# A change to a kernel

A Trainium2 kernel in Tile for eight cores. Each change is traced through the code before it is run; then its result is given, and at the end why.

## The inputs

From the reference program:

~~~python
kernel_name = 'mk_conv_preact_d2_conv_nchw64_8ecc4f'
_drawn_inputs = setup_float32
def setup_float32(seed: int = 0):
    np.random.seed(seed)
    _w = jnp.asarray
    def _rec_inputs():
        import jax
        import jax.numpy as jnp
        _gk = jax.random.key(0)
        x = -0.000125 + 0.9999 * jax.random.normal(jax.random.fold_in(_gk, 1), (8, 64, 256, 256), jnp.float32)
        return x
    x = _rec_inputs()
    def _L0_conv_setup():
        import jax, jax.numpy as jnp
        import numpy as np
        from jax import lax
        KERNEL = 3
        STRIDE = 1
        PADDING = 1
        DILATION = 1
        key = jax.random.key(0)
        k1, k2, k3, k4, k5 = jax.random.split(key, 5)
        B, C, H, W = (8, 64, 256, 256)
        x = jax.random.normal(k1, (B, C, H, W), dtype=jnp.float32)
        depthwise_weights = jax.random.normal(k2, (C, 1, KERNEL, KERNEL), dtype=jnp.float32)
        pointwise_weights = jax.random.normal(k3, (C, C, 1, 1), dtype=jnp.float32)
        attention_weights = jax.random.normal(k4, (C, C), dtype=jnp.float32)
        global_attention_weight = jax.random.normal(k5, (C, C), dtype=jnp.float32)
        return {'x': x, 'depthwise_weights': depthwise_weights, 'pointwise_weights': pointwise_weights, 'attention_weights': attention_weights, 'global_attention_weight': global_attention_weight}
    _L0_conv_all = _L0_conv_setup()
    _L0_conv_in = {k: v for k, v in _L0_conv_all.items() if k in ('depthwise_weights', 'pointwise_weights', 'attention_weights', 'global_attention_weight', )}
    del _L0_conv_all
    def _L1_conv_setup():
        import jax, jax.numpy as jnp
        import numpy as np
        from jax import lax
        B, CIN, COUT, K, H, W = (32, 64, 64, 3, 160, 160)
        STRIDE, PAD = (1, 1)
        key = jax.random.key(0)
        kx, kw = jax.random.split(key)
        x = jax.random.normal(kx, (B, CIN, H, W), dtype=jnp.float32)
        fan_in, fan_out = (CIN * K * K, COUT * K * K)
        std = float(np.sqrt(2.0 / (fan_in + fan_out)))
        w = jax.random.normal(kw, (COUT, CIN, K, K), dtype=jnp.float32) * std
        return {'x': x, 'w': w}
    _L1_conv_all = _L1_conv_setup()
    _L1_conv_in = {k: v for k, v in _L1_conv_all.items() if k in ('w', )}
    del _L1_conv_all
    return {
        "x": x,
        "L0_conv_depthwise_weights": _L0_conv_in["depthwise_weights"],
        "L0_conv_pointwise_weights": _L0_conv_in["pointwise_weights"],
        "L0_conv_attention_weights": _L0_conv_in["attention_weights"],
        "L0_conv_global_attention_weight": _L0_conv_in["global_attention_weight"],
        "L1_conv_w": _L1_conv_in["w"],
    }
def setup_float32(seed=0):
    import zlib
    import numpy as np
    out = dict(_drawn_inputs(seed))
    spreads = {}
    factors = {}
    for name, (base, spread) in spreads.items():
        noise = np.random.default_rng([zlib.crc32(name.encode()), seed]).standard_normal(out[name].shape)
        drawn = base * np.exp(spread * noise) if base else spread * noise
        out[name] = jnp.asarray(drawn.astype(out[name].dtype))
    for name, factor in factors.items():
        out[name] = (out[name] * factor).astype(out[name].dtype)
    return out
def setup_inputs():
    return {k: jnp.asarray(v).astype(jnp.bfloat16) for k, v in setup_float32(0).items()}
~~~

## The kernel

This version passes the check below.

~~~python
from contextlib import ExitStack
import numpy as np
from concourse import mybir
import concourse.bass as bass
from concourse.libnrt import PhysicalAddress, logical_to_physical_core_id
from concourse.kernels.custom_comms.operand import get_peer_info
BF = mybir.dt.bfloat16
F16 = mybir.dt.float16
F32 = mybir.dt.float32
ET = mybir.EngineType
ALU = mybir.AluOpType
ACT = mybir.ActivationFunctionType
AX = mybir.AxisListType
NPIX = 65536
U = 4
ALL8 = [list(range(8))]
def input_shard_spec():
    return {}
def _peer(arm):
    base = arm.logical - arm.logical % 8
    dst = PhysicalAddress.from_phys(logical_to_physical_core_id(base, arm.node_id_4))
    return get_peer_info(PhysicalAddress.from_phys(int(arm) % 128), dst)
def _const_table():
    t = np.zeros((128, 470), np.float32)
    p = np.arange(128)
    t[p, p] = 1.0
    t[:, 128:256] = (p[:, None] // 2 == p[None, :] // 2) * (0.5 / NPIX)
    t[:64, 342:470] = (p[:64, None] // 2 == (p[None, :] % 64) // 2) * 0.5
    sel = np.zeros((10, 11), np.float32)
    for ky in range(3):
        for kx in range(3):
            k = ky * 3 + kx
            sel[0, k] = 1
            if ky == 0:
                sel[5, k] = -1
            if ky == 2:
                sel[4, k] = -1
            if kx == 0:
                sel[3, k] = -1
            if kx == 2:
                sel[2, k] = -1
            if ky != 1 and kx != 1:
                sel[{(0, 0): 9, (0, 2): 8, (2, 0): 7, (2, 2): 6}[(ky, kx)], k] = 1
            t[:, 256 + k] = (256 - (ky != 1)) * (256 - (kx != 1)) / NPIX
    sel[0, 9] = 1
    sel[1, 10] = 1
    t[:64, 265] = 1
    t[64:, 266] = 1
    t[:80, 267:278] = np.tile(sel, (8, 1))
    t[p, 278 + p % 64] = 1
    return t
def _core_table():
    t = np.zeros((8, 128, 10), np.float32)
    for r in range(8):
        t[r, :, 0] = t[r, :, 2] = t[r, :, 3] = r == 0
        t[r, :, 1] = t[r, :, 4] = t[r, :, 5] = r == 7
        t[r, :, 6] = r != 0
        t[r, :, 7] = r != 7
        t[r, :, 8] = 1
        t[r, :, 9] = 1
        if r == 0:
            t[r, :64, 8] = 0
        if r == 7:
            t[r, 64:, 9] = 0
    return t
def kernel(tc, ins, outs):
    nc = tc.nc
    x, out = ins["x"], outs[0]
    ctab = nc.inline_tensor(_const_table(), name="ctab")
    mtab = nc.inline_tensor(_core_table(), name="mtab")
    pid = nc.sync.partition_id()
    row0 = nc.sync.snap(pid * 32)
    rtop = nc.sync.snap(((pid + 7) & 7) * 32 + 30)
    rbot = nc.sync.snap(((pid + 1) & 7) * 32)
    pid_a = nc.scalar.partition_id()
    dep = mybir.DependencyInfo(mybir.DependencyClass.Sync, mybir.DependencyReason.DATA)
    with (
        tc.sbuf_pool(name="keep", bufs=1) as kp,
        tc.sbuf_pool(name="small", bufs=2) as sp,
        tc.sbuf_pool(name="sgn", bufs=2) as gp,
        tc.sbuf_pool(name="x1p", bufs=3) as x1p,
        tc.sbuf_pool(name="op", bufs=3) as op,
        tc.psum_pool(name="ps1", bufs=2) as ps1,
        tc.psum_pool(name="ps2", bufs=2) as ps2,
        ExitStack() as stack,
        tc.manual_schedule(engines={ET.PE, ET.Activation, ET.DVE, ET.SP}),
    ):
        def small_ps(name):
            return ps1.tile([128, 2, 512], F32, name=name, tag="c1")
        X = [kp.tile([128, 36, 256], BF, name=f"x{u}") for u in range(U)]
        def load_x(u, chunks):
            xb = x[2 * u:2 * u + 2].rearrange("b c y w -> (b c) y w")
            n = 32 // chunks
            ld = []
            for c in range(chunks):
                ld.append(nc.sync.dma_start(out=X[u][:, 2 + n * c:2 + n * c + n, :], in_=xb[:, bass.ds(row0 + n * c, n), :]))
            ld.append(nc.sync.dma_start(out=X[u][:, 0:2, :], in_=xb[:, bass.ds(rtop, 2), :]))
            ld.append(nc.sync.dma_start(out=X[u][:, 34:36, :], in_=xb[:, bass.ds(rbot, 2), :]))
            return ld
        CT = kp.tile([128, 470], F32, name="CT")
        MK = kp.tile([128, 10], F32, name="MK")
        junk_v = kp.tile([128, 2048], BF, name="junk_v")
        junk_a = kp.tile([128, 2048], BF, name="junk_a")
        W1 = kp.tile([128, 9, 64], F16, name="W1")
        W2 = kp.tile([128, 9, 64], F16, name="W2")
        ID16 = kp.tile([128, 64], F16, name="ID16")
        WC32 = kp.tile([128, 64], F32, name="WC32")
        wp_cm = tc.sbuf_pool(name="setup", bufs=1)
        wp = wp_cm.__enter__()
        AG = wp.tile([64, 2, 64], BF, name="AG")
        PB = wp.tile([64, 64], BF, name="PB")
        DWB = wp.tile([128, 9], BF, name="DWB")
        WB = wp.tile([64, 576], BF, name="WB")
        warm = wp.tile([1, 1], F32, name="warm")
        nc.gpsimd.memset(warm[:], 0.0)
        nc.scalar.dma_start(out=AG[:, 0, :], in_=ins["L0_conv_attention_weights"][:, :])
        nc.scalar.dma_start(out=AG[:, 1, :], in_=ins["L0_conv_global_attention_weight"][:, :])
        nc.scalar.dma_start(out=PB[:], in_=ins["L0_conv_pointwise_weights"].rearrange("k c a b -> k (c a b)"))
        nc.scalar.activation(out=warm[:], in_=warm[:], func=ACT.Exp)
        dwv = ins["L0_conv_depthwise_weights"].rearrange("c o a b -> c (o a b)")
        nc.sync.dma_start(out=CT[:], in_=ctab[:, :])
        load_x(0, 4)
        nc.sync.dma_start(out=MK[:], in_=mtab[bass.ds(pid, 1), :, :].rearrange("o p f -> (o p) f"))
        nc.sync.dma_start(out=DWB[0:64, :], in_=dwv)
        nc.sync.dma_start(out=DWB[64:128, :], in_=dwv)
        nc.sync.dma_start(out=WB[:], in_=ins["L1_conv_w"].rearrange("o i a b -> o (i a b)"))
        ident = CT[:, 0:128]
        PM = CT[:, 128:256]
        NCNT = CT[:, 256:265]
        HM = CT[:, 265:267]
        SEL = CT[0:80, 267:278]
        IDUP = CT[:, 278:342]
        PM64 = CT[0:64, 342:470]
        P = {}
        def stats_chunk(u, c):
            if c == 0:
                P[u] = (sp.tile([128, 2, 4], F32, name="part"), sp.tile([128, 10], F32, name="ST"))
            part, ST = P[u]
            xu = X[u]
            xc = xu[:, 2 + 8 * c:10 + 8 * c, :].rearrange("p y w -> p (y w)")
            nc.vector.tensor_scalar(out=junk_v[:], in0=xc, scalar1=1.0, scalar2=0.0, op0=ALU.mult, op1=ALU.add,
                                    accum_out=part[:, 0, c:c + 1])
            nc.scalar.activation(out=junk_a[:], in_=xc, func=ACT.Square, accum_out=part[:, 1, c:c + 1])
            if c == 3:
                nc.vector.tensor_reduce(out=ST[:, 4:6], in_=xu[:, 2:34:31, :], op=ALU.add, axis=AX.X)
                nc.vector.tensor_reduce(out=ST[:, 2:4], in_=xu[:, 2:34, 0:256:255].rearrange("p y w -> p w y"), op=ALU.add, axis=AX.X)
                nc.vector.tensor_copy(out=ST[:, 6:10].rearrange("p (a b) -> p a b", a=2), in_=xu[:, 2:34:31, 0:256:255])
        def stats_close(u):
            part, ST = P[u]
            nc.vector.tensor_tensor(out=ST[:, 4:10], in0=ST[:, 4:10], in1=MK[:, 0:6], op=ALU.mult)
            nc.vector.tensor_reduce(out=ST[:, 0:2], in_=part[:], op=ALU.add, axis=AX.X)
        def stats_send(u):
            ST = P.pop(u)[1]
            pt = small_ps("pt")
            nc.tensor.matmul(pt[0:10, 0, 0:128], lhsT=ST[:], rhs=ident, start=True, stop=True)
            mine = kp.tile([10, 128], F32, name="mine", tag="mine")
            done = nc.vector.tensor_copy(out=mine[:], in_=pt[0:10, 0, 0:128])
            every = sp.tile([80, 128], F32, name="every")
            with tc.collective(replica_groups=ALL8, shared_outs=[every[:]], sems=1, alternate_barrier_sems=True) as cc:
                (recv,) = cc.sems
                inc = cc.remote_dma_broadcast_einops(every[:], mine[:], remote_sem=recv, repeat="R p f -> S (R p) f")
                cc.wait_inc(recv, inc, acquire=[every[:]])
            return every, done
        def weights1():
            SM = wp.tile([64, 2, 64], F32, name="SM")
            mx = wp.tile([64, 2], F32, name="mx")
            ssum = wp.tile([64, 2], F32, name="ssum")
            nc.vector.tensor_reduce(out=mx[:], in_=AG[:], op=ALU.max, axis=AX.X, negate=True)
            for i in range(2):
                nc.scalar.activation(out=SM[:, i, :], in_=AG[:, i, :], func=ACT.Exp, bias=mx[:, i:i + 1], accum_out=ssum[:, i:i + 1])
            PF = wp.tile([64, 64], F32, name="PF")
            nc.gpsimd.tensor_copy(out=PF[:], in_=PB[:])
            rs = wp.tile([64, 2], F32, name="rs")
            nc.vector.reciprocal(out=rs[:], in_=ssum[:])
            for i in range(2):
                nc.gpsimd.tensor_scalar(out=SM[:, i, :], in0=SM[:, i, :], scalar1=rs[:, i:i + 1], scalar2=None, op0=ALU.mult)
            pa = small_ps("pa")
            nc.tensor.matmul(pa[0:64, 0, 0:64], lhsT=PF[:], rhs=ident[0:64, 0:64], start=True, stop=True)
            nc.tensor.matmul(pa[0:64, 1, 0:64], lhsT=SM[:, 1, :], rhs=ident[0:64, 0:64], start=True, stop=True)
            yield
            PT = wp.tile([64, 64], F32, name="PT")
            GT = wp.tile([64, 64], F32, name="GT")
            nc.vector.tensor_copy(out=PT[:], in_=pa[0:64, 0, 0:64])
            nc.vector.tensor_copy(out=GT[:], in_=pa[0:64, 1, 0:64])
            pb = small_ps("pb")
            nc.tensor.matmul(pb[0:64, 0, 0:64], lhsT=PT[:], rhs=SM[:, 0, :], start=True, stop=True)
            yield
            UD = wp.tile([64, 2, 64], F32, name="UD")
            for i in range(2):
                nc.vector.tensor_copy(out=UD[:, i, :], in_=pb[0:64, 0, 0:64])
            nc.tensor.matmul(pb[:, 1, 0:64], lhsT=UD[:].rearrange("p a b -> p (a b)"), rhs=GT[:], start=True, stop=True)
            yield
            MT = wp.tile([128, 64], F32, name="MT")
            nc.vector.tensor_copy(out=MT[:], in_=pb[:, 1, 0:64])
            DW = wp.tile([128, 9], F32, name="DW")
            nc.gpsimd.tensor_copy(out=DW[:], in_=DWB[:])
            nc.gpsimd.tensor_scalar(out=WC32[:], in0=MT[:], scalar1=DW[:, 4:5], scalar2=None, op0=ALU.mult)
            for k in range(9):
                nc.gpsimd.tensor_scalar(out=W1[:, k, :], in0=MT[:], scalar1=DW[:, k:k + 1], scalar2=None, op0=ALU.mult)
            nc.gpsimd.tensor_copy(out=ID16[:], in_=IDUP)
        def weights2():
            AB = wp.tile([64, 576], F32, name="AB")
            WS = wp.tile([64, 576], F32, name="WS")
            ms = wp.tile([64, 1], F32, name="ms")
            nc.vector.tensor_scalar(out=AB[:], in0=WB[:], scalar1=-1.0, scalar2=1.0, op0=ALU.max, op1=ALU.min)
            nc.scalar.activation(out=WS[:], in_=AB[:], func=ACT.Sign)
            nc.vector.tensor_reduce(out=ms[:], in_=AB[:], op=ALU.add, axis=AX.X, apply_absolute_value=True)
            nc.vector.tensor_scalar(out=ms[:], in0=ms[:], scalar1=1.0 / 576, scalar2=None, op0=ALU.mult)
            BWD = wp.tile([64, 9, 2, 64], F16, name="BWD")
            wsv = WS[:].rearrange("p (i k) -> p k i", k=9)
            for h in range(2):
                nc.gpsimd.tensor_scalar(out=BWD[:, :, h, :], in0=wsv, scalar1=ms[:], scalar2=None, op0=ALU.mult)
            pw = small_ps("pw")
            for k in range(9):
                nc.tensor.matmul(pw[:, k // 8, (k % 8) * 64:(k % 8) * 64 + 64],
                                 lhsT=BWD[:, k].rearrange("p a b -> p (a b)"), rhs=ID16[0:64, :], start=True, stop=True)
            nc.scalar.copy(out=W2[:, 0:8, :].rearrange("p k c -> p (k c)"), in_=pw[:, 0, :])
            nc.scalar.copy(out=W2[:, 8, :], in_=pw[:, 1, 0:64])
        def prep(u, every):
            pg = small_ps("pg")
            nc.tensor.matmul(pg[:, 0, 0:11], lhsT=every[:], rhs=SEL, start=True, stop=True)
            S = sp.tile([128, 11], F32, name="S")
            nc.vector.tensor_copy(out=S[:], in_=pg[:, 0, 0:11])
            yield
            pm = small_ps("pm")
            nc.tensor.matmul(pm[:, 0, 0:2], lhsT=PM, rhs=S[:, 9:11], start=True, stop=True)
            C = sp.tile([128, 12], F32, name="C")
            m, e2, v, std, r_, nb = (C[:, i:i + 1] for i in range(6))
            rt, nbt, rb, nbb = (C[:, i:i + 1] for i in range(6, 10))
            nc.vector.tensor_copy(out=C[:, 0:2], in_=pm[:, 0, 0:2])
            nc.vector.tensor_tensor(out=v, in0=m, in1=m, op=ALU.mult)
            nc.vector.tensor_tensor(out=v, in0=e2, in1=v, op=ALU.subtract)
            nc.vector.tensor_scalar(out=v, in0=v, scalar1=0.0, scalar2=1e-5, op0=ALU.max, op1=ALU.add)
            nc.scalar.activation(out=std, in_=v, func=ACT.Sqrt)
            nc.vector.reciprocal(out=r_, in_=std)
            nc.vector.scalar_tensor_tensor(out=nb, in0=m, scalar=-1.0, in1=r_, op0=ALU.mult, op1=ALU.mult)
            nc.vector.tensor_scalar(out=C[:, 6:8], in0=C[:, 4:6], scalar1=MK[:, 6:7], scalar2=None, op0=ALU.mult)
            WCT = sp.tile([128, 64], F16, name="WCT")
            NT = sp.tile([128, 3, 2], F32, name="NT")
            K[u] = dict(WCT=WCT, NT=NT, m=m)
            def norm(a, b, s, t):
                v_ = X[u][:, a:b, :].rearrange("p y w -> p (y w)")
                nc.vector.tensor_scalar(out=v_.bitcast(F16), in0=v_, scalar1=s, scalar2=t, op0=ALU.mult, op1=ALU.add)
            norm(0, 2, rt, nbt)
            norm(2, 5, r_, nb)
            nc.vector.scalar_tensor_tensor(out=WCT[:], in0=IDUP, scalar=std, in1=WC32[:], op0=ALU.mult, op1=ALU.add)
            norm(17, 21, r_, nb)
            T = sp.tile([128, 9], F32, name="T")
            TM = sp.tile([128, 2, 9, 2], F32, name="TM")
            TH = sp.tile([128, 9, 2, 2], F16, name="TH")
            T2 = sp.tile([64, 2], F32, name="T2")
            nc.vector.tensor_scalar(out=T[:], in0=NCNT, scalar1=nb, scalar2=None, op0=ALU.mult)
            nc.vector.tensor_scalar(out=S[:, 0:9], in0=S[:, 0:9], scalar1=r_, scalar2=1.0 / NPIX, op0=ALU.mult, op1=ALU.mult)
            nc.vector.tensor_tensor(out=T[:], in0=S[:, 0:9], in1=T[:], op=ALU.add)
            for h in range(2):
                nc.vector.tensor_scalar(out=TM[:, 0, :, h], in0=T[:], scalar1=HM[:, h:h + 1], scalar2=None, op0=ALU.mult)
            nc.vector.tensor_copy(out=TH[:, :, 0, :], in_=TM[:, 0])
            nc.vector.tensor_tensor(out=TM[:, 1], in0=TM[:, 0], in1=TH[:, :, 0, :], op=ALU.subtract)
            nc.vector.tensor_copy(out=TH[:, :, 1, :], in_=TM[:, 1])
            yield
            pth = small_ps("pth")
            for k in range(9):
                nc.tensor.matmul(pth[0:64, 0, 0:4], lhsT=W1[:, k, :], rhs=TH[:, k].rearrange("p a b -> p (a b)"), start=(k == 0), stop=(k == 8))
            nc.vector.tensor_reduce(out=T2[:], in_=pth[0:64, 0, 0:4].rearrange("p (a b) -> p b a", a=2), op=ALU.add, axis=AX.X, negate=True)
            norm(5, 8, r_, nb)
            norm(21, 24, r_, nb)
            yield
            pq = small_ps("pq")
            nc.tensor.matmul(pq[:, 0, 0:2], lhsT=PM64, rhs=T2[:], start=True, stop=True)
            nc.vector.tensor_copy(out=NT[:, 0, :], in_=pq[:, 0, 0:2])
            nc.vector.tensor_scalar(out=NT[:, 1, :], in0=NT[:, 0, :], scalar1=MK[:, 8:9], scalar2=None, op0=ALU.mult)
            nc.vector.tensor_scalar(out=NT[:, 2, :], in0=NT[:, 0, :], scalar1=MK[:, 9:10], scalar2=None, op0=ALU.mult)
            nc.vector.tensor_scalar(out=C[:, 8:10], in0=C[:, 4:6], scalar1=MK[:, 7:8], scalar2=None, op0=ALU.mult)
            norm(34, 36, rb, nbb)
            norm(14, 17, r_, nb)
            norm(31, 34, r_, nb)
            yield
            norm(8, 14, r_, nb)
            norm(24, 31, r_, nb)
            yield
        TAPS = [(1, 1), (0, 1), (2, 1), (0, 0), (1, 0), (2, 0), (0, 2), (1, 2), (2, 2)]
        OC = [slice(1, 256), slice(0, 256), slice(0, 255)]
        IC = [slice(0, 255), slice(0, 256), slice(1, 256)]
        SS = {}
        X1 = {}
        K = {}
        PS = {}
        def conv1_mm(u, i):
            if i == 1:
                SS[u] = gp.tile([128, 2, 18, 256], BF, name="SS")
            p = PS[u, i] = ps1.tile([128, 2, 512], F32, name="pc1", tag="c1")
            pv = p[:].rearrange("p b (y w) -> p b y w", w=256)
            xn = X[u][:].bitcast(F16)
            for t, (ky, kx) in enumerate(TAPS):
                wt = K[u]["WCT"] if (ky, kx) == (1, 1) else W1[:, ky * 3 + kx, :]
                for rg in (0, 64):
                    for cg in (0, 64):
                        b = cg // 4 + ky
                        rows = slice(b, b + 18, 17) if i == 0 else slice(b + 2 * i - 1, b + 2 * i + 1)
                        nc.tensor.matmul(pv[cg:cg + 64, rg // 64, :, OC[kx]], lhsT=wt[rg:rg + 64, :],
                                         rhs=xn[rg:rg + 64, rows, IC[kx]], start=(t == 0), stop=(t == 8))
        def conv1_ev(u, i):
            pv = PS.pop((u, i))[:].rearrange("p b (y w) -> p b y w", w=256)
            NT = K[u]["NT"]
            for b in range(2):
                if i == 0:
                    for e, q in ((1, 0), (2, 17)):
                        nc.scalar.activation(out=SS[u][:, b, q, :], in_=pv[:, b, e - 1, :], func=ACT.Sign,
                                             scale=MK[:, 7 + e:8 + e], bias=NT[:, e, b:b + 1])
                else:
                    nc.scalar.activation(out=SS[u][:, b, 2 * i - 1:2 * i + 1, :], in_=pv[:, b], func=ACT.Sign,
                                         bias=NT[:, 0, b:b + 1])
            if i:
                X1[u, i] = x1p.tile([128, 2, 2, 256], BF, name="X1")
                nc.vector.tensor_copy(out=X1[u, i][:], in_=pv)
        def conv1(u, i):
            conv1_mm(u, i)
            conv1_ev(u, i)
        def conv2(u, j, O):
            p = ps2.tile([128, 2, 512], F32, name="pc2")
            pv = p[:].rearrange("p b (y w) -> p b y w", w=256)
            for t, (ky, kx) in enumerate(TAPS):
                for rg in (0, 64):
                    for cg in (0, 64):
                        nc.tensor.matmul(pv[cg:cg + 64, rg // 64, :, OC[kx]], lhsT=W2[rg:rg + 64, ky * 3 + kx, :],
                                         rhs=SS[u][rg:rg + 64, cg // 64, 2 * j + ky:2 * j + ky + 2, IC[kx]],
                                         start=(t == 0), stop=False)
            for rg in (0, 64):
                for cg in (0, 64):
                    nc.tensor.matmul(pv[cg:cg + 64, rg // 64], lhsT=ID16[rg:rg + 64, :],
                                     rhs=X1[u, j + 1][rg:rg + 64, cg // 64], start=False, stop=True)
            if j % 2 == 0:
                nc.scalar.activation(out=O[:], in_=pv, func=ACT.Identity, bias=K[u]["m"])
            else:
                nc.vector.tensor_scalar(out=O[:], in0=pv, scalar1=K[u]["m"], scalar2=None, op0=ALU.add)
        def ship(u, j, O):
            land = lp.tile([128, 7, 2, 2, 256], BF, name="land")
            ob = out[2 * u:2 * u + 2].rearrange("b c (g y) w -> (b c) g y w", g=16)[:, :, 2 * j:2 * j + 2, :]
            with tc.collective(replica_groups=ALL8, shared_outs=[land[:]], sems=1, stream=f"ship{j % 3}", alternate_barrier_sems=True) as cc:
                (recv,) = cc.sems
                for arm in tc.SwitchCoreId([ET.Pool, ET.SP], n=256):
                    r = arm.logical % 8
                    if r == 0:
                        nc.sync.dma_start(out=ob[:, 0:2], in_=O[:])
                        cc.wait_entry_barrier(synchronizes=[land[:]])
                        cc.wait_inc(recv, 3 * 16 + 4 * 8, acquire=[land[:]])
                        nc.sync.dma_start(out=ob[:, 2:8], in_=land[:, 0:3].rearrange("p r h y w -> p (r h) y w"))
                        nc.sync.dma_start(out=ob[:, 8:16], in_=land[:, 3:7].rearrange("p r h y w -> p (r h) y w"))
                    else:
                        p = _peer(arm)
                        cc.remote_dma(land[:, r - 1], O[:], remote_sem=recv, pid=p.peer_pid,
                                      routing_id=p.peer_routing_id, dma_engine_mask=p.peer_dma_mask)
        w1 = weights1()
        for c in range(4):
            next(w1, None)
            stats_chunk(0, c)
        stats_close(0)
        ev0, sent = stats_send(0)
        for u in range(1, U):
            for ld in load_x(u, 4):
                tc.add_manual_dep(ld.ins, sent.ins.name, dep, reason="loads behind the exchange")
        weights2()
        wp_cm.__exit__(None, None, None)
        lp = stack.enter_context(tc.sbuf_pool(name="lp", bufs=5))
        STEPS = [1, 2, 0]
        g = prep(0, ev0)
        next(g)
        next(g)
        conv1_mm(0, 1)
        next(g)
        next(g)
        conv1_ev(0, 1)
        conv1(0, 2)
        next(g)
        conv1(0, 0)
        ev = None
        for u in range(U):
            more = u + 1 < U
            def between(slot):
                nonlocal ev, g
                if not more:
                    return
                if slot < 4:
                    stats_chunk(u + 1, slot)
                    if slot == 3:
                        stats_close(u + 1)
                elif slot == 4:
                    ev, _ = stats_send(u + 1)
                elif slot == 8:
                    g = prep(u + 1, ev)
                    next(g)
                elif 8 < slot < 13:
                    next(g)
            for j in range(8):
                if j + 3 <= 8:
                    conv1(u, j + 3)
                elif more:
                    conv1(u + 1, STEPS[j - 6])
                between(2 * j)
                O = op.tile([128, 2, 2, 256], BF, name="O")
                conv2(u, j, O)
                ship(u, j, O)
                between(2 * j + 1)
            if more:
                conv1(u + 1, 0)
~~~

## The check

Each version is built for the chip and then run in the instruction-level simulator with its race detector on. The run must end, and the outputs must be finite and agree with the reference within bounds. A version can fail by a data race, a semaphore race, a deadlock, NaN or inf, wrong values, a read of memory that it has not written, or a refusal by the build. The simulator fills memory that was never written with NaN and refuses most reads of bytes that still belong to an earlier tile. Tile gives a tile its slot at its first write; tiles of one tag take their slots in the order in which the code first writes them, while other ready work may be reordered; a deadlock over slots is found when the kernel is built.

## Change 1, to the kernel above

~~~diff
--- before.py
+++ after.py
@@ -16,10 +16,13 @@
 ALL8 = [list(range(8))]
 def input_shard_spec():
     return {}
-def _peer(arm):
+def _to_rank0(arm, r):
     base = arm.logical - arm.logical % 8
-    dst = PhysicalAddress.from_phys(logical_to_physical_core_id(base, arm.node_id_4))
-    return get_peer_info(PhysicalAddress.from_phys(int(arm) % 128), dst)
+    src, dst = (PhysicalAddress.from_phys(logical_to_physical_core_id(base + i, arm.node_id_4)) for i in (r, 0))
+    return get_peer_info(src, dst)
+def _increments(arm, ranks):
+    return sum(bin(_to_rank0(arm, r).peer_dma_mask).count("1") for r in ranks)
+GROUPS = [range(1, 4), range(4, 8)]
 def _const_table():
     t = np.zeros((128, 470), np.float32)
     p = np.arange(128)
@@ -78,7 +81,7 @@
         tc.sbuf_pool(name="keep", bufs=1) as kp,
         tc.sbuf_pool(name="small", bufs=2) as sp,
         tc.sbuf_pool(name="sgn", bufs=2) as gp,
-        tc.sbuf_pool(name="x1p", bufs=3) as x1p,
+        tc.sbuf_pool(name="x1p", bufs=4) as x1p,
         tc.sbuf_pool(name="op", bufs=3) as op,
         tc.psum_pool(name="ps1", bufs=2) as ps1,
         tc.psum_pool(name="ps2", bufs=2) as ps2,
@@ -113,18 +116,20 @@
         WB = wp.tile([64, 576], BF, name="WB")
         warm = wp.tile([1, 1], F32, name="warm")
         nc.gpsimd.memset(warm[:], 0.0)
+        nc.scalar.dma_start(out=CT[:], in_=ctab[:, :])
         nc.scalar.dma_start(out=AG[:, 0, :], in_=ins["L0_conv_attention_weights"][:, :])
         nc.scalar.dma_start(out=AG[:, 1, :], in_=ins["L0_conv_global_attention_weight"][:, :])
         nc.scalar.dma_start(out=PB[:], in_=ins["L0_conv_pointwise_weights"].rearrange("k c a b -> k (c a b)"))
         nc.scalar.activation(out=warm[:], in_=warm[:], func=ACT.Exp)
         dwv = ins["L0_conv_depthwise_weights"].rearrange("c o a b -> c (o a b)")
-        nc.sync.dma_start(out=CT[:], in_=ctab[:, :])
         load_x(0, 4)
         nc.sync.dma_start(out=MK[:], in_=mtab[bass.ds(pid, 1), :, :].rearrange("o p f -> (o p) f"))
         nc.sync.dma_start(out=DWB[0:64, :], in_=dwv)
         nc.sync.dma_start(out=DWB[64:128, :], in_=dwv)
         nc.sync.dma_start(out=WB[:], in_=ins["L1_conv_w"].rearrange("o i a b -> o (i a b)"))
+        IDB = kp.tile([128, 128], BF, name="IDB")
         ident = CT[:, 0:128]
+        nc.gpsimd.tensor_copy(out=IDB[:], in_=ident)
         PM = CT[:, 128:256]
         NCNT = CT[:, 256:265]
         HM = CT[:, 265:267]
@@ -132,21 +137,50 @@
         IDUP = CT[:, 278:342]
         PM64 = CT[0:64, 342:470]
         P = {}
-        def stats_chunk(u, c):
-            if c == 0:
+        def stats_first():
+            P[0] = (sp.tile([128, 2, 4], F32, name="part"), sp.tile([128, 10], F32, name="ST"))
+            part, ST = P[0]
+            sq = sp.tile([128, 2, 4], F32, name="sq")
+            fold = ps2.tile([128, 2, 512], F32, name="pc2")
+            xu = X[0]
+            nc.gpsimd.memset(part[:], 0.0)
+            for c in range(4):
+                yield
+                xc = xu[:, 2 + 8 * c:10 + 8 * c, :].rearrange("p y w -> p (y w)")
+                for q in range(4):
+                    nc.tensor.matmul(fold[:, 0, :], lhsT=IDB[:], rhs=xc[:, 512 * q:512 * q + 512],
+                                     start=(c == 0 and q == 0), stop=(c == 3 and q == 3))
+                nc.scalar.activation(out=junk_a[:, 0:1280], in_=xc[:, 0:1280], func=ACT.Square, accum_out=sq[:, 0, c:c + 1])
+                nc.vector.scalar_tensor_tensor(out=junk_v[:, 0:768], in0=xc[:, 1280:2048], scalar=1.0, in1=xc[:, 1280:2048],
+                                               op0=ALU.mult, op1=ALU.mult, accum_out=sq[:, 1, c:c + 1])
+                if c in (0, 3):
+                    nc.vector.tensor_reduce(out=ST[:, 4 + c // 3:5 + c // 3], in_=xu[:, 2 + 31 * (c // 3), :], op=ALU.add, axis=AX.X)
+            nc.vector.tensor_reduce(out=ST[:, 2:4], in_=xu[:, 2:34, 0:256:255].rearrange("p y w -> p w y"), op=ALU.add, axis=AX.X)
+            nc.vector.tensor_copy(out=ST[:, 6:10].rearrange("p (a b) -> p a b", a=2), in_=xu[:, 2:34:31, 0:256:255])
+            nc.vector.tensor_tensor(out=ST[:, 4:10], in0=ST[:, 4:10], in1=MK[:, 0:6], op=ALU.mult)
+            nc.vector.tensor_reduce(out=ST[:, 1:2], in_=sq[:].rearrange("p a b -> p (a b)"), op=ALU.add, axis=AX.X)
+            nc.vector.tensor_reduce(out=ST[:, 0:1], in_=fold[:, 0, :], op=ALU.add, axis=AX.X)
+        def keep_warm(n):
+            w = ps2.tile([128, 2, 512], F32, name="pc2")
+            for i in range(n):
+                nc.tensor.matmul(w[:, 0, :], lhsT=IDB[:], rhs=X[0][:, 2:4, :].rearrange("p y w -> p (y w)"), start=True, stop=True)
+        def stats_sums(u, c):
+            if u not in P:
                 P[u] = (sp.tile([128, 2, 4], F32, name="part"), sp.tile([128, 10], F32, name="ST"))
+            xc = X[u][:, 2 + 8 * c:10 + 8 * c, :].rearrange("p y w -> p (y w)")
+            nc.vector.tensor_scalar(out=junk_v[:], in0=xc, scalar1=1.0, scalar2=0.0, op0=ALU.mult, op1=ALU.add,
+                                    accum_out=P[u][0][:, 0, c:c + 1])
+        def stats_squares(u, c):
+            if u not in P:
+                P[u] = (sp.tile([128, 2, 4], F32, name="part"), sp.tile([128, 10], F32, name="ST"))
+            xc = X[u][:, 2 + 8 * c:10 + 8 * c, :].rearrange("p y w -> p (y w)")
+            nc.scalar.activation(out=junk_a[:], in_=xc, func=ACT.Square, accum_out=P[u][0][:, 1, c:c + 1])
+        def stats_close(u):
             part, ST = P[u]
             xu = X[u]
-            xc = xu[:, 2 + 8 * c:10 + 8 * c, :].rearrange("p y w -> p (y w)")
-            nc.vector.tensor_scalar(out=junk_v[:], in0=xc, scalar1=1.0, scalar2=0.0, op0=ALU.mult, op1=ALU.add,
-                                    accum_out=part[:, 0, c:c + 1])
-            nc.scalar.activation(out=junk_a[:], in_=xc, func=ACT.Square, accum_out=part[:, 1, c:c + 1])
-            if c == 3:
-                nc.vector.tensor_reduce(out=ST[:, 4:6], in_=xu[:, 2:34:31, :], op=ALU.add, axis=AX.X)
-                nc.vector.tensor_reduce(out=ST[:, 2:4], in_=xu[:, 2:34, 0:256:255].rearrange("p y w -> p w y"), op=ALU.add, axis=AX.X)
-                nc.vector.tensor_copy(out=ST[:, 6:10].rearrange("p (a b) -> p a b", a=2), in_=xu[:, 2:34:31, 0:256:255])
-        def stats_close(u):
-            part, ST = P[u]
+            nc.vector.tensor_reduce(out=ST[:, 4:6], in_=xu[:, 2:34:31, :], op=ALU.add, axis=AX.X)
+            nc.vector.tensor_reduce(out=ST[:, 2:4], in_=xu[:, 2:34, 0:256:255].rearrange("p y w -> p w y"), op=ALU.add, axis=AX.X)
+            nc.vector.tensor_copy(out=ST[:, 6:10].rearrange("p (a b) -> p a b", a=2), in_=xu[:, 2:34:31, 0:256:255])
             nc.vector.tensor_tensor(out=ST[:, 4:10], in0=ST[:, 4:10], in1=MK[:, 0:6], op=ALU.mult)
             nc.vector.tensor_reduce(out=ST[:, 0:2], in_=part[:], op=ALU.add, axis=AX.X)
         def stats_send(u):
@@ -210,6 +244,7 @@
             wsv = WS[:].rearrange("p (i k) -> p k i", k=9)
             for h in range(2):
                 nc.gpsimd.tensor_scalar(out=BWD[:, :, h, :], in0=wsv, scalar1=ms[:], scalar2=None, op0=ALU.mult)
+            yield
             pw = small_ps("pw")
             for k in range(9):
                 nc.tensor.matmul(pw[:, k // 8, (k % 8) * 64:(k % 8) * 64 + 64],
@@ -241,42 +276,50 @@
             def norm(a, b, s, t):
                 v_ = X[u][:, a:b, :].rearrange("p y w -> p (y w)")
                 nc.vector.tensor_scalar(out=v_.bitcast(F16), in0=v_, scalar1=s, scalar2=t, op0=ALU.mult, op1=ALU.add)
-            norm(0, 2, rt, nbt)
-            norm(2, 5, r_, nb)
-            nc.vector.scalar_tensor_tensor(out=WCT[:], in0=IDUP, scalar=std, in1=WC32[:], op0=ALU.mult, op1=ALU.add)
-            norm(17, 21, r_, nb)
             T = sp.tile([128, 9], F32, name="T")
             TM = sp.tile([128, 2, 9, 2], F32, name="TM")
             TH = sp.tile([128, 9, 2, 2], F16, name="TH")
             T2 = sp.tile([64, 2], F32, name="T2")
-            nc.vector.tensor_scalar(out=T[:], in0=NCNT, scalar1=nb, scalar2=None, op0=ALU.mult)
-            nc.vector.tensor_scalar(out=S[:, 0:9], in0=S[:, 0:9], scalar1=r_, scalar2=1.0 / NPIX, op0=ALU.mult, op1=ALU.mult)
-            nc.vector.tensor_tensor(out=T[:], in0=S[:, 0:9], in1=T[:], op=ALU.add)
-            for h in range(2):
-                nc.vector.tensor_scalar(out=TM[:, 0, :, h], in0=T[:], scalar1=HM[:, h:h + 1], scalar2=None, op0=ALU.mult)
-            nc.vector.tensor_copy(out=TH[:, :, 0, :], in_=TM[:, 0])
-            nc.vector.tensor_tensor(out=TM[:, 1], in0=TM[:, 0], in1=TH[:, :, 0, :], op=ALU.subtract)
-            nc.vector.tensor_copy(out=TH[:, :, 1, :], in_=TM[:, 1])
+            def window_sums():
+                nc.vector.tensor_scalar(out=T[:], in0=NCNT, scalar1=nb, scalar2=None, op0=ALU.mult)
+                nc.vector.tensor_scalar(out=S[:, 0:9], in0=S[:, 0:9], scalar1=r_, scalar2=1.0 / NPIX, op0=ALU.mult, op1=ALU.mult)
+                nc.vector.tensor_tensor(out=T[:], in0=S[:, 0:9], in1=T[:], op=ALU.add)
+                for h in range(2):
+                    nc.vector.tensor_scalar(out=TM[:, 0, :, h], in0=T[:], scalar1=HM[:, h:h + 1], scalar2=None, op0=ALU.mult)
+                nc.vector.tensor_copy(out=TH[:, :, 0, :], in_=TM[:, 0])
+                nc.vector.tensor_tensor(out=TM[:, 1], in0=TM[:, 0], in1=TH[:, :, 0, :], op=ALU.subtract)
+                nc.vector.tensor_copy(out=TH[:, :, 1, :], in_=TM[:, 1])
+            if u:
+                window_sums()
+                yield
+            nc.vector.scalar_tensor_tensor(out=WCT[:], in0=IDUP, scalar=std, in1=WC32[:], op0=ALU.mult, op1=ALU.add)
+            norm(0, 2, rt, nbt)
+            norm(2, 5, r_, nb)
+            norm(17, 21, r_, nb)
+            if not u:
+                window_sums()
+            yield
+            norm(5, 9, r_, nb)
+            norm(21, 25, r_, nb)
             yield
             pth = small_ps("pth")
             for k in range(9):
                 nc.tensor.matmul(pth[0:64, 0, 0:4], lhsT=W1[:, k, :], rhs=TH[:, k].rearrange("p a b -> p (a b)"), start=(k == 0), stop=(k == 8))
             nc.vector.tensor_reduce(out=T2[:], in_=pth[0:64, 0, 0:4].rearrange("p (a b) -> p b a", a=2), op=ALU.add, axis=AX.X, negate=True)
-            norm(5, 8, r_, nb)
-            norm(21, 24, r_, nb)
             yield
             pq = small_ps("pq")
             nc.tensor.matmul(pq[:, 0, 0:2], lhsT=PM64, rhs=T2[:], start=True, stop=True)
             nc.vector.tensor_copy(out=NT[:, 0, :], in_=pq[:, 0, 0:2])
             nc.vector.tensor_scalar(out=NT[:, 1, :], in0=NT[:, 0, :], scalar1=MK[:, 8:9], scalar2=None, op0=ALU.mult)
             nc.vector.tensor_scalar(out=NT[:, 2, :], in0=NT[:, 0, :], scalar1=MK[:, 9:10], scalar2=None, op0=ALU.mult)
+            yield
             nc.vector.tensor_scalar(out=C[:, 8:10], in0=C[:, 4:6], scalar1=MK[:, 7:8], scalar2=None, op0=ALU.mult)
             norm(34, 36, rb, nbb)
             norm(14, 17, r_, nb)
             norm(31, 34, r_, nb)
             yield
-            norm(8, 14, r_, nb)
-            norm(24, 31, r_, nb)
+            norm(9, 14, r_, nb)
+            norm(25, 31, r_, nb)
             yield
         TAPS = [(1, 1), (0, 1), (2, 1), (0, 0), (1, 0), (2, 0), (0, 2), (1, 2), (2, 2)]
         OC = [slice(1, 256), slice(0, 256), slice(0, 255)]
@@ -285,7 +328,7 @@
         X1 = {}
         K = {}
         PS = {}
-        def conv1_mm(u, i):
+        def conv1_mm(u, i, after={}):
             if i == 1:
                 SS[u] = gp.tile([128, 2, 18, 256], BF, name="SS")
             p = PS[u, i] = ps1.tile([128, 2, 512], F32, name="pc1", tag="c1")
@@ -299,6 +342,8 @@
                         rows = slice(b, b + 18, 17) if i == 0 else slice(b + 2 * i - 1, b + 2 * i + 1)
                         nc.tensor.matmul(pv[cg:cg + 64, rg // 64, :, OC[kx]], lhsT=wt[rg:rg + 64, :],
                                          rhs=xn[rg:rg + 64, rows, IC[kx]], start=(t == 0), stop=(t == 8))
+                if t in after:
+                    next(after[t])
         def conv1_ev(u, i):
             pv = PS.pop((u, i))[:].rearrange("p b (y w) -> p b y w", w=256)
             NT = K[u]["NT"]
@@ -329,77 +374,97 @@
                 for cg in (0, 64):
                     nc.tensor.matmul(pv[cg:cg + 64, rg // 64], lhsT=ID16[rg:rg + 64, :],
                                      rhs=X1[u, j + 1][rg:rg + 64, cg // 64], start=False, stop=True)
-            if j % 2 == 0:
-                nc.scalar.activation(out=O[:], in_=pv, func=ACT.Identity, bias=K[u]["m"])
+            m = K[u]["m"]
+            if u == 0 and j == 1:
+                nc.scalar.activation(out=O[:, 0], in_=pv[:, 0], func=ACT.Identity, bias=m)
+                nc.vector.tensor_scalar(out=O[:, 1], in0=pv[:, 1], scalar1=m, scalar2=None, op0=ALU.add)
+            elif j % 2 == 0:
+                nc.scalar.activation(out=O[:], in_=pv, func=ACT.Identity, bias=m)
             else:
-                nc.vector.tensor_scalar(out=O[:], in0=pv, scalar1=K[u]["m"], scalar2=None, op0=ALU.add)
+                nc.vector.tensor_scalar(out=O[:], in0=pv, scalar1=m, scalar2=None, op0=ALU.add)
         def ship(u, j, O):
             land = lp.tile([128, 7, 2, 2, 256], BF, name="land")
             ob = out[2 * u:2 * u + 2].rearrange("b c (g y) w -> (b c) g y w", g=16)[:, :, 2 * j:2 * j + 2, :]
-            with tc.collective(replica_groups=ALL8, shared_outs=[land[:]], sems=1, stream=f"ship{j % 3}", alternate_barrier_sems=True) as cc:
-                (recv,) = cc.sems
+            with tc.collective(replica_groups=ALL8, shared_outs=[land[:]], sems=2, stream=f"ship{j % 3}", alternate_barrier_sems=True) as cc:
                 for arm in tc.SwitchCoreId([ET.Pool, ET.SP], n=256):
                     r = arm.logical % 8
                     if r == 0:
                         nc.sync.dma_start(out=ob[:, 0:2], in_=O[:])
                         cc.wait_entry_barrier(synchronizes=[land[:]])
-                        cc.wait_inc(recv, 3 * 16 + 4 * 8, acquire=[land[:]])
-                        nc.sync.dma_start(out=ob[:, 2:8], in_=land[:, 0:3].rearrange("p r h y w -> p (r h) y w"))
-                        nc.sync.dma_start(out=ob[:, 8:16], in_=land[:, 3:7].rearrange("p r h y w -> p (r h) y w"))
+                        for sem, g in zip(cc.sems, GROUPS):
+                            a, b = g[0], g[-1] + 1
+                            cc.wait_inc(sem, _increments(arm, g), acquire=[land[:, a - 1:b - 1]])
+                            nc.sync.dma_start(out=ob[:, 2 * a:2 * b], in_=land[:, a - 1:b - 1].rearrange("p r h y w -> p (r h) y w"))
                     else:
-                        p = _peer(arm)
-                        cc.remote_dma(land[:, r - 1], O[:], remote_sem=recv, pid=p.peer_pid,
+                        p = _to_rank0(arm, r)
+                        cc.remote_dma(land[:, r - 1], O[:], remote_sem=cc.sems[r > 3], pid=p.peer_pid,
                                       routing_id=p.peer_routing_id, dma_engine_mask=p.peer_dma_mask)
         w1 = weights1()
+        s0 = stats_first()
+        next(s0)
         for c in range(4):
             next(w1, None)
-            stats_chunk(0, c)
-        stats_close(0)
-        ev0, sent = stats_send(0)
+            next(s0, None)
+        nc.scalar.activation(out=warm[:], in_=warm[:], func=ACT.Sqrt)
+        w2 = weights2()
+        ev, sent = stats_send(0)
         for u in range(1, U):
             for ld in load_x(u, 4):
                 tc.add_manual_dep(ld.ins, sent.ins.name, dep, reason="loads behind the exchange")
-        weights2()
+        next(w2)
+        keep_warm(8)
+        g = prep(0, ev)
+        next(g)
+        next(g)
+        keep_warm(8)
+        for c in range(4):
+            stats_squares(1, c)
+        next(g)
+        conv1_mm(0, 1, after={5: g})
+        next(g)
+        conv1_ev(0, 1)
+        next(g)
+        conv1_mm(0, 2)
+        next(w2, None)
+        conv1_ev(0, 2)
+        next(g)
+        conv1(0, 3)
         wp_cm.__exit__(None, None, None)
         lp = stack.enter_context(tc.sbuf_pool(name="lp", bufs=5))
-        STEPS = [1, 2, 0]
-        g = prep(0, ev0)
-        next(g)
-        next(g)
-        conv1_mm(0, 1)
-        next(g)
-        next(g)
-        conv1_ev(0, 1)
-        conv1(0, 2)
-        next(g)
-        conv1(0, 0)
-        ev = None
+        D = [1, 0, 2, 3, 4, 5, 6, 7]
         for u in range(U):
-            more = u + 1 < U
+            more, more2 = u + 1 < U, u + 2 < U
             def between(slot):
                 nonlocal ev, g
-                if not more:
-                    return
-                if slot < 4:
-                    stats_chunk(u + 1, slot)
-                    if slot == 3:
-                        stats_close(u + 1)
-                elif slot == 4:
+                if u == 0 and 1 <= slot <= 4:
+                    stats_sums(1, slot - 1)
+                    if slot == 4:
+                        stats_close(1)
+                if more and slot == (5 if u == 0 else 2):
                     ev, _ = stats_send(u + 1)
-                elif slot == 8:
+                lead = 8 if u == 0 else 6
+                if more and slot == lead:
                     g = prep(u + 1, ev)
-                    next(g)
-                elif 8 < slot < 13:
-                    next(g)
-            for j in range(8):
-                if j + 3 <= 8:
-                    conv1(u, j + 3)
-                elif more:
-                    conv1(u + 1, STEPS[j - 6])
-                between(2 * j)
+                if more and slot >= lead:
+                    next(g, None)
+                if more2 and slot in (3, 5, 7, 14):
+                    c = (3, 5, 7, 14).index(slot)
+                    stats_squares(u + 2, c)
+                    stats_sums(u + 2, c)
+                    if c == 3:
+                        stats_close(u + 2)
+            C1 = [[3, 0], [4], [5], [6], [7], [8]]
+            if u == 0:
+                C1[0:2] = [[], [0, 4]]
+            if u == 1:
+                C1[0] = [2, 3, 0]
+            for p in range(8):
+                for i in C1[p] if p < 6 else ():
+                    conv1(u, i)
+                if p >= 6 + (u == 0) and more:
+                    conv1(u + 1, p - 5 - (u == 0))
+                between(2 * p)
                 O = op.tile([128, 2, 2, 256], BF, name="O")
-                conv2(u, j, O)
-                ship(u, j, O)
-                between(2 * j + 1)
-            if more:
-                conv1(u + 1, 0)
+                conv2(u, D[p], O)
+                ship(u, D[p], O)
+                between(2 * p + 1)
~~~

### Trace

**1. The hunks.**
- `_to_rank0`, `_increments`, `GROUPS` replace `_peer`. The source address now comes from the logical rank.
- `x1p` goes from 3 to 4 bufs.
- The CT load moves to the scalar queue.
- `IDB` is new in `keep`, a bf16 identity.
- `stats_first` is new: `sq`, a `pc2` PSUM tile, ACT and DVE squares.
- `keep_warm` is new, on `pc2`.
- `stats_sums`, `stats_squares` and `stats_close` split the old chunk.
- `weights2` becomes a generator.
- `prep` has moved yields and norm ranges.
- `conv1_mm` takes `after`.
- `conv2` splits O between ACT and DVE for u=0, j=1.
- `ship` uses two semaphores.
- The driver changes the order through `D` and `C1`, and closes `setup` later.

**2. Space.** Bytes per partition, padded to 32.
- keep: X 73728, CT 1888, MK 64, junk 8192, W1 and W2 2304, ID16 128, WC32 256, IDB 256, mine 512. Total 87328.
- sgn 36864; x1p 4×2048 = 8192; op 6144; lp 5×14336 = 71680.
- small, per buffer: part 32, ST 64, sq 32, every 512, S 64, C 64, WCT 128, NT 32, T 64, TM 160, TH 96, T2 32. That is 1280, times 2 = 2560.

The sum is 212768. The Trainium skill's SBUF page gives about 208 KiB usable, 212992. It fits, by at most about 200 bytes. The margin is thin, and a small builder reservation could break it, but no printed line shows one. `setup` is far smaller than `lp` and is closed before `lp` opens.

For PSUM, `fold`, `w` and `p` all carry `name="pc2"`. Do they share a tag? `X` uses distinct names in a one-buffer pool and all four live at once, so the name decides. That gives 4 banks for c1 and 4 for pc2.

**3. `stats_first`.** `next(s0)` stops before c=0. Four more calls run c=0, 1, 2, 3, and the last also runs the tail. The matmuls give `out[m,n] = xc[m,n]`, and 16 of them accumulate into one 512-column fp32 bank, `start` only at c=0,q=0 and `stop` at c=3,q=3. The weights1 matmuls in between go to c1 banks, so no `start` clears fold's bits, which the PSUM page says reach only one bank. The reduce gives the sum in ST[:,0].

Squares: ACT covers 0:1280 and DVE 1280:2048, into `sq[:,0,c]` and `sq[:,1,c]`. All 8 columns are written before the reduce. ST[:,4] is row 2 and ST[:,5] row 33, as before, and 2:4 and 6:10 are also filled. Does `accum_out` of `scalar_tensor_tensor` with `op1=ALU.mult` add? The Trainium skill does not say. ACT's accumulator adds by the activation-tables page; the DVE form stays a small doubt. `part` of u=0 is only memset and has no reader.

`IDB` is filled from CT, whose DMA is emitted before it, so the first matmul has a tracked producer.

**4. `keep_warm`.** The first call reads X[0] rows 2:4 as bf16. The second follows `norm(2,5)`, so f16 bits are read as bf16. Can these be NaN? An f16 near ±8 has exponent bits 10010 at most, giving a bf16 exponent of at most 151: finite. Nothing reads `w`. PE against DVE on X is an ordinary tracked dependency.

**5. `prep` yields.** u=0: S; WCT, norms 0:5 and 17:21, window sums; norms 5:9, 21:25; pth; pq and NT; 34:36, 14:17, 31:34; 9:14, 25:31. Seven calls are made before the loop: two, one, one inside `after={5: g}`, then three. Rows 0..35 are each normalised once.

conv1(0,1) reads rows 1..4 and 17..20: ready after the second yield. conv1(0,2) reads 3..6 and 19..22, conv1(0,3) 5..8 and 21..24: ready. conv1(0,0) at p=1 reads 0..2, 17..19, 16..18, 33..35: all done.

u>0 has eight yields. For u+1=1, slots 8..15 drive it; conv1(1,1) at p=7 comes after slots 8..13, six calls, and the sixth writes NT. For later ones, slots 6..13; conv1(2,1) at p=6 follows slots 6..11, again six. conv1(2,2) at p=7 needs 3..6 and 19..22, done at the fourth. No conv1 read precedes its norm.

**6. c1 slots under fixed PE order.** In conv1_mm(0,1) `pc1` holds one slot, then `pth` takes the other and its DVE reduce frees it, then `pq` takes that one. `conv1_ev(0,1)` needs NT from `pq`. A strict ring would put `pq` on pc1's slot and hang, but slots come from a free pool, so `pq` takes pth's. For pc1(0,2) and `pw`, both slots are free by then, and `pw` is drained by two ACT copies that precede `conv1_ev(0,2)`. No cycle forms.

**7. X1 and SS order.** conv2(j) reads SS rows 2j..2j+3 and X1[j+1].
- u=0: j=1 needs steps 1, 2, 3, present. At p=1, 0 and 4 run, then j=0 needs 0, 1, 2. X1 1..4 are then live in four slots. At p=2 step 5 takes tile 1's slot, read at p=1. p=7: j=7 needs 7, 8 and row 17 from step 0.
- u=1: step 1 came at p=7, p=0 runs 2, 3, 0. u=2 and 3: 1 and 2 come early, p=0 runs 3, 0. Step 4 takes the slot of the old step 8, read at the previous p=7. With three slots this would stick; with four it drains.
- SS[2] takes SS[0]'s slot during u=1, after its last conv2.

**8. Statistics.** `P[1]` is made by the squares before the loop, sums at slots 1..4, close at 4, send at 5, prep at 8. For u+2, slots 3, 5, 7, 14 with close at 14, send at slot 2 of the next u, prep at 6. X[u+2] is still raw. part and ST have two buffers; ST[2] takes ST[0]'s slot, long read; part[3] at u=1 slot 3 takes part[1]'s, last read at close(1). C[u+2] replaces C[u] only after conv2(u,7) read `m`. X[1] loads wait on `sent` alone, so the early ACT squares make no cycle.

**9. `ship`.** Ranks 1..3 increment `cc.sems[False]`, ranks 4..7 `cc.sems[True]`; each wait counts only its group's mask bits. The old constant was 3·16 + 4·8 = 80. Popcounts of 16 and 8 reproduce it as 48 and 32, and the count is now taken from the very mask each sender passes. Each wait acquires land[:,0:3] or [:,3:7], exactly what its DMA then reads. Stream 1 is now used back to back (j=7, then j=1), with alternating barrier semaphores and the entry barrier still before remote writes; the builder's reuse rule is not printed. The loop's `g` is local to `ship`.

**10. `conv2` split.** ACT reads bank 0 of `pv`, DVE bank 1: different banks, so no collision under the PSUM page. The two halves of O are both written before the DMA.

**11. Weighing.** No fault was followed to the end. Residual risks are the thin space margin, the accumulator form, and the repeated stream. The riskiest new access is X1[0,5] over tile 1, closed by `C1[0:2] = [[], [0, 4]]` together with `D` placing j=0 at p=1 and `bufs=4`. The forecast is a pass.

Verdict before the run: it passes the check (chance of passing: 77 in 100).

### Result

The version passed the check.

## Why change 1 passed

A near version read memory that it had not written, or went out of bounds:

~~~text
concourse.bass_interp.WorkerFailure: Worker process crashed during simulation: 1 (exit code 1), 2 (exit code 1), 3 (exit code 1), 4 (exit code 1), 5 (exit code 1), 6 (exit code 1), 7 (exit code 1), 8 (exit code 1)
Worker 1 raised RuntimeError: Attempt to read data for sbuf tensor NT_3065 (id: 78) accessed memory that's uninitialized
(The other workers' errors are in this exception's `raised`, and on stderr.)
~~~

From that version to this one:

~~~diff
--- before.py
+++ after.py
@@ -443,7 +443,8 @@
                 if more and slot == (5 if u == 0 else 2):
                     ev, _ = stats_send(u + 1)
-                if more and slot == 8:
+                lead = 8 if u == 0 else 6
+                if more and slot == lead:
                     g = prep(u + 1, ev)
-                if more and 8 <= slot < 16:
+                if more and slot >= lead:
                     next(g, None)
                 if more2 and slot in (3, 5, 7, 14):
@@ -456,9 +457,11 @@
             if u == 0:
                 C1[0:2] = [[], [0, 4]]
+            if u == 1:
+                C1[0] = [2, 3, 0]
             for p in range(8):
                 for i in C1[p] if p < 6 else ():
                     conv1(u, i)
-                if p >= 6 and more:
-                    conv1(u + 1, p - 5)
+                if p >= 6 + (u == 0) and more:
+                    conv1(u + 1, p - 5 - (u == 0))
                 between(2 * p)
                 O = op.tile([128, 2, 2, 256], BF, name="O")
~~~

The weakest point is that `conv1_ev` reads `NT` as a bias while `prep` writes `NT` in a later resumption. For u>0, `prep` has eight pieces: sums; `pm` with `window_sums()`; `WCT` and first norms; `norm(5, 9)`; `pth`; `pq` with `NT`; edge norms; last norms. `NT` is written in the sixth.

The near version began at `slot == 8` and issued `conv1(u + 1, p - 5)` from p=6. By then slots 8 to 11 had made four calls, so `conv1_ev(1, 1)` came before any write of `NT`. That fits the message: all eight workers crashed, and the one error printed, worker 1's, calls `NT_3065` uninitialized. The message names no instruction, but the only readers of `NT` are `conv1_ev` and the two `tensor_scalar` lines of `prep` that follow its write, and u=0 makes its five calls before `conv1_ev(0, 1)`, so the reader is that one.

Here `p >= 6 + (u == 0)` delays u=0 to p=7, after slots 8 to 13: six calls. For later u, `lead = 8 if u == 0 else 6` gives slots 6 to 11 before p=6: six again. `p - 5 - (u == 0)` still gives step 1 first, and `C1[0] = [2, 3, 0]` supplies the step 2 that u=0 no longer prepares. The rule, from the code and the message: a tile's write must be issued before its read, since dependency tracking cannot order a read after a write not yet traced.

On a chip. No chip run of this version is shown, and a pass in the simulator leaves that open.

The trace in hindsight. Only step 7 is found wrong, on the `X1` slots. Step 5 decided it: "six calls, and the sixth writes NT" recounts correctly for slots 8 to 13 and 6 to 11. Step 11 ranked `X1[0,5]` as riskiest, though the near run broke on `NT`, which step 5 had closed. The sum 212768 recounts correctly. The pass settles for the checker that the space fits, that the DVE accumulator adds, and that reuse of stream 1 is accepted; step 9 had left that reuse rule open. Step 7 counts `X1` 1..4 as live at p=1, but `conv2(0, 1)` at p=0 had already made the last read of tile 2, so only 1, 3 and 4 are still needed. With the free pool of step 6, step 5 therefore need not wait for tile 1's slot, and the claim that three slots "would stick" does not follow; no run shows it. Step 6's free-pool reading also leaned on the builder; the pass is consistent with it.

To carry over. When a generator's start or the use of its results is moved in an unrolled schedule, count the resumptions made before each consumer, for the first and the later trips separately, against the piece that writes each tile the consumer reads.
